# A change to a kernel

A Trainium2 kernel in raw Bass. Each change is traced through the code before it is run; then its result is given, and at the end why.

## The inputs

From the reference program:

~~~python
kernel_name = 'mk_decoder_postln_d1_seqx_r8_0ee990'
~~~

The reference program's inputs, by name, type and shape:

~~~text
x: float32 [8, 128, 128]
ctx_1024: float32 [8, 77, 128]
L0_attn_Wq: float32 [128, 128]
L0_attn_bq: float32 [128]
L0_attn_Wk: float32 [128, 128]
L0_attn_bk: float32 [128]
L0_attn_Wv: float32 [128, 128]
L0_attn_bv: float32 [128]
L0_attn_Wpos: float32 [128, 128]
L0_attn_Wout: float32 [128, 128]
L0_attn_bout: float32 [128]
L0_attn_u_bias: float32 [16, 8]
L0_attn_v_bias: float32 [16, 8]
L0_attn_ln_gamma: float32 [128]
L0_attn_ln_beta: float32 [128]
L0_ffn_Wr: float32 [128, 16]
L0_ffn_Wg: float32 [16, 128, 64]
L0_ffn_Wu: float32 [16, 128, 64]
L0_ffn_Wd: float32 [16, 64, 128]
L0_ffn_Sg: float32 [128, 128]
L0_ffn_Su: float32 [128, 128]
L0_ffn_Sd: float32 [128, 128]
~~~

## The kernel

This version passes the check below. Parts that the changes do not touch are left out, as marked.

~~~python
from contextlib import ExitStack
import concourse.bass as bass
from concourse import mybir
P = 128
ALU = mybir.AluOpType
ACT = mybir.ActivationFunctionType
AX = mybir.AxisListType.X
F32 = mybir.dt.float32
F32R = mybir.dt.float32r
F16 = mybir.dt.float16
BF16 = mybir.dt.bfloat16
U32 = mybir.dt.uint32
B, T, D = 8, 128, 128
S = 77
H, DH = 16, 8
E, F = 16, 64
HG = 4
NG = H // HG
PARTS = 4
POS = 2 * T
KPT = B * T + POS
CI = 16
NCH = T // CI
GL = 2
HF = NG // GL
UNITS = NCH * HF
SLOTS = 3
IH = 2
TI = T // IH
TM = B * T // P // IH
UH = UNITS // IH
UCOL = 2 * 512
BLK = 32
NBLK = UCOL // BLK
G = 2
GN = B // G
GT = GN * T
Q = 4
QN = B // Q
PAIRS = E // 2
HID = PAIRS + 1
EPS = 1e-5
VW = 2 * DH + 1
HW = 64
SC = DH ** -0.5
BIG = 1e30
SHARED = PAIRS
NK = G * HID
KEY_HI, KEY_LO, QUERY_HI, QUERY_LO = range(4)
JOBS = ([("table", 0, 0, 0), ("table", 0, 1, 0)]
        + [("query", 0, g, s) for g in (0, 1) for s in (0, 1)]
        + [("key", e, g, 0) for g in (0, 1) for e in (0, 1)]
        + [("query", 0, g, s) for g in (2, 3) for s in (0, 1)]
        + [("key", e, g, 0) for g in (2, 3) for e in (0, 1)]
        + [("query", 1, g, s) for g in range(4) for s in (0, 1)])
FIRST_JOBS, SECOND_JOBS = 10, 18
JOBS_DVE = [n for n in range(len(JOBS)) if (n % 2 == 1 if n < FIRST_JOBS else n % 4 == 1)]
JOBS_ACT = [n for n in range(len(JOBS)) if n not in JOBS_DVE]
CQ = TI // CI
PAIR_SLOTS = 3
def decoder_block(nc, x, ctx_n, ctx_t, w_proj, w_r, w_ffn, w_down, cols, rows, pos_emb, ident_d, sel_d, tie_d, out):
    es = ExitStack()
    with es:
        def sb(name, shape, dt):
            return es.enter_context(nc.sbuf_tensor(name, shape, dt))
        def sem(name):
            return es.enter_context(nc.semaphore(name))
        ps = es.enter_context(nc.psum_tensor("ps", [P, 8, 512], F32))
        x_sb = sb("x_sb", [P, B, D], F32)
# ... lines 70 to 75 left out
        ident = sb("ident", [P, P], F32)
        st = sb("st", [P, B, 6], F32)
        mv = sb("mv", [P, B, 2], F32)
        ve = sb("ve", [P, B], F32)
        half = sb("half", [P, B], F32)
        rstd = sb("rstd", [P, B], F32)
        xh = sb("xh", [P, B, D], F32)
        ctxv = xh[:, :, :].rearrange("p b (h d) -> p b h d", h=H)
        xnT = sb("xnT", [P, B * T], F32)
        x2T = xnT
        xnT_i = xnT[:, :].rearrange("p (b a i) -> p b a i", b=B, a=IH)
        qb = sb("qb", [P, 2], F32)
        kp_c = sb("kp_c", [P, 2, KPT], F16)
# ... lines 89 to 95 left out
        vp = sb("vp", [P, B, H, VW], F16)
# ... lines 97 to 100 left out
        ph = sb("ph", [P, IH, H, B, TI], F16)
        pl = sb("pl", [P, IH, H, B, TI], F16)
# ... lines 103 to 106 left out
        rec = sb("rec", [P, B, H], F32)
# ... lines 108 to 111 left out
        def per_tile(v):
            return v.rearrange("p (b c) -> p b c", b=B)
        q_c_f = q_c[:, :, :, :, :].rearrange("p a i s t -> p (a i s t)").bitcast(F32)
        z, x1 = (per_tile(q_c_f[:, n * B * D:(n + 1) * B * D]) for n in range(2))
        kp_c_f = kp_c[:, :, :].rearrange("p a t -> p (a t)").bitcast(F32)
        ct, p2 = (per_tile(kp_c_f[:, n * B * S:(n + 1) * B * S]) for n in range(2))
# ... lines 118 to 120 left out
        cn = sb("cn", [P, B, D], F32)[:, :, :]
        pr, key, s1, s2, cw, tie = (sb(n, [P, B, E], F32)[:, :, :] for n in ("pr", "key", "s1", "s2", "cw", "tie"))
        x2 = sb("x2", [P, B, D], F32)[:, :, :]
# ... lines 124 to 129 left out
        o_sb = per_tile(pl_f[:, 0:B * D])
        def unit(u):
            return ps[:, 2 * (u % SLOTS):2 * (u % SLOTS) + 2, :]
        def place_of(u):
            return CQ * (u // UH) + u % CQ, u // CQ % HF
        def batch_of(t, bl):
            return 2 * (t % TM) + bl
        def rows_of(bl):
            return slice(TI * bl, TI * (bl + 1))
        def pv_bank(t):
            return 6 if t < TM else 2 * (t % 2)
        def sems(*names):
            return [sem(n) for n in names]
        x_in = sems("x_in0", "x_in1")
        id_in, wp_in, pe_in, cl_in, rw_in, wf_in, wr_in = sems(
            "id_in", "wp_in", "pe_in", "cl_in", "rw_in", "wf_in", "wr_in")
        ctx_in, moe_in, out_done = sems("ctx_in", "moe_in", "out_done")
        cwT_zero, picks_set, copies_zero, copies_set, rep_ps, rep_act, rep_dve = sems(
            "cwT_zero", "picks_set", "copies_zero", "copies_set", "rep_ps", "rep_act", "rep_dve")
        q_in = [sem(f"q_in{n}") for n in range(PAIR_SLOTS)]
        dve_step, half_set, qd_zero, warm_set, consts_set = sems("dve_step", "half_set", "qd_zero", "warm_set", "consts_set")
        act_warm = sem("act_warm")
        var_ready, rstd_ready, xh_ready, xT_ps, xnT_ready, qb_ready = sems(
            "var_ready", "rstd_ready", "xh_ready", "xT_ps", "xnT_ready", "qb_ready")
        p_ps, k_ps, q_ps, v_ps, kp_hi, kp_lo, q_hi, q_lo = sems(
            "p_ps", "k_ps", "q_ps", "v_ps", "kp_hi", "kp_lo", "q_hi", "q_lo")
        v_hi, v_lo, wf_hi, wf_lo, xb_ready = sems("v_hi", "v_lo", "wf_hi", "wf_lo", "xb_ready")
        bvT_ps, bvT_ready, bias_ps, bias_ready = sems("bvT_ps", "bvT_ready", "bias_ps", "bias_ready")
        scores, shift_ready, shifted, p_f32, p_hi, p_lo = sems(
            "scores", "shift_ready", "shifted", "p_f32", "p_hi", "p_lo")
        pv_ps, ctxv_ready, ctxT_ps, ctxT_ready, y1_ps = sems("pv_ps", "ctxv_ready", "ctxT_ps", "ctxT_ready", "y1_ps")
        x1_ready, x1T_ps, x1T_ready, s2_ps, nm2_ready, p2_ready, p2T_ps, p2T_ready, o2_ps = sems(
            "x1_ready", "x1T_ps", "x1T_ready", "s2_ps", "nm2_ready", "p2_ready", "p2T_ps", "p2T_ready", "o2_ps")
        z_ready, ctxu_ready = sems("z_ready", "ctxu_ready")
        x2_ready, x2T_ps, x2h_ready, x2T_ready, x2l_ready = sems(
            "x2_ready", "x2T_ps", "x2h_ready", "x2T_ready", "x2l_ready")
        lg_ps, lg_ready, pr_ready, cw_ready, cwT_ps, cwT_hi, cwT_ready = sems(
            "lg_ps", "lg_ready", "pr_ready", "cw_ready", "cwT_ps", "cwT_hi", "cwT_ready")
        gate_ps, up_ps, th_ready, ga_ready, gu_ready, cwr_ps, cwr_ready, hid_ready, y_tile, o_ready = sems(
            "gate_ps", "up_ps", "th_ready", "ga_ready", "gu_ready", "cwr_ps", "cwr_ready", "hid_ready", "y_tile",
            "o_ready")
        def steps(text):
            return [(w.rstrip("0123456789"), int(w[len(w.rstrip("0123456789")):])) for w in text.split()]
        PE_STEPS = steps("""
            scores0 job10 job11 scores1 shift0 job12 job13 scores2 job14 shift1 job15 job16 job17 scores3 shift2
            query1 scores4 shift3 job18 job19 scores5 shift4 job20 job21 scores6 job22 shift5 job23 job24 scores7
            job25 shift6 value0 value1 scores8 shift7 scores9 shift8 scores10 shift9 pv0 scores11 shift10 pv1
            scores12 shift11 ctxT0 scores13 shift12 pv2 scores14 shift13 scores15 shift14 pv3 shift15 attn0
            warm1 warm6 ctxT1 warm1 attn1 norm0 warm1 cross0 warm1 pv4 probs0 pv5 norm1 pv6 mix0 cross1
            warm2 pv7 ctxT2 probs1 warm2 mix1 attn2 warm3 ctxT3 warm2 attn3 warm2 next0 warm6 next1 lg0 lg1
            gate_up0 norm2 norm3 cross2 cross3 gate_up1 gate_up2 probs2 down0 mix2 cwT0 gate_up3 probs3 cwr1
            gate_up4 cwr2 gate_up5 mix3 cwr3 down1 cwr4 down2 cwr5 down3 gate_up6 next2 cwr6 gate_up7 next3
            cwr7 gate_up8 lg2 lg3 down4 cwr8 gate_up9 down5 gate_up10 down6 cwT1 down7 gate_up11 cwr10 down8
            gate_up12 cwr11 gate_up13 down9 cwr12 down10 gate_up14 cwr13 down11 cwr14 gate_up15 down12
            gate_up16 cwr15 gate_up17 cwr16 down13 cwr17 down14 down15 down16 down17""")
        ACT_STEPS = steps("""
            job10 job11 shift0 job12 job14 shift1 job15 job16 shift2 query1 shift3 job18 job19 shift4 job20 job22
            shift5 job23 job24 shift6
            value0 value1 shift7 shift8 shift9 shift10 shift11 ctxT0
            shift12 shift13 shift14 shift15 ctxT1 norm0 cross0 probs0 norm1 cross1 ctxT2 probs1 ctxT3 next0
            next1 gate_up0 norm2 router0 norm3 cross2 gate_up1 gate_up2 probs2 cross3 cwT0 gate_up3 cwr1
            probs3 gate_up4 cwr2 cwr3 cwr4 gate_up5 cwr5 gate_up6 cwr6 next2 gate_up7 cwr7 gate_up8 next3
            router1 gate_up9 cwr8 gate_up10 cwT1 gate_up11 cwr10 gate_up12 gate_up13 cwr11 cwr12 gate_up14
            cwr13 gate_up15 cwr14 gate_up16 cwr15 gate_up17 cwr16 cwr17""")
        DVE_STEPS = steps("""
            scores0 scores1 job13 scores2 job17 scores3 query1 scores4 scores5 job21 scores6
            scores7 job25 value0 value1 scores8 scores9 scores10 pv0
            scores11 pv1 scores12 scores13 pv2 scores14 scores15 pv3 attn0 norm0 attn1 cross0 norm1 pv4 pv5
            pv6 cross1 mix0 pv7 mix1 next0 attn2 next1 attn3 router0 norm2 norm3 hidden0 cross2 cross3 pick0
            hidden1 cwT0 hidden2 hidden3 mix2 mix3 hidden4 next2 hidden5 next3 hidden6 hidden7 hidden8
            router1 pick1 hidden9 cwT1 hidden10 hidden11 y0 hidden12 hidden13 y1 o0 hidden14 o1 hidden15
            hidden16 hidden17 y2 y3 o2 o3""")
        POOL_STEPS = steps("""
            shift0 shift1 shift2 shift3 shift4 shift5 shift6 shift7 shift8 shift9 pv0 pv1 shift10 shift11
            shift12 pv2 shift13 pv3 shift14 attn0 shift15 attn1 pv4 pv5 mix0 pv6 pv7 mix1 rest0 attn2 rest1
            attn3 hidden1 hidden2 hidden3 mix2 hidden4 mix3 hidden5 rest2 hidden6 rest3 hidden7 hidden8
            hidden10 y0 hidden11 hidden12 y1 hidden13 hidden14 hidden15 hidden16 hidden17 y2 y3""")
        NORMS = [s for s in DVE_STEPS if s[0] in ("attn", "mix", "y")]
        def norm_no(stage, q):
            return Q + NORMS.index((stage, q))
        def mid(q):
            return 6 + q % 2
        def y_place(b):
            return (5, b * D) if b < GN else (6 + (b - GN) // QN, (b - GN) % QN * D)
        CW_BANK = 4
        WARM_BANK = 5
        def routed(k):
            return k % HID != 0
        def n_routed(k):
            return k - k // HID
        def job_bank(n):
            return (0, 1, 2, 5)[n % 4] if n < FIRST_JOBS else 6 + n % 2 if n < SECOND_JOBS else 7 - n % 2
        def wait_job(engine, n):
            mine, done = (JOBS_DVE, rep_dve) if n in JOBS_DVE else (JOBS_ACT, rep_act)
            engine.wait_ge(done, mine.index(n) + 1)
        def wait_jobs(engine, n):
            engine.wait_ge(rep_act, sum(m <= n for m in JOBS_ACT))
            engine.wait_ge(rep_dve, sum(m <= n for m in JOBS_DVE))
        def job_views(n):
            kind, part, g, s = JOBS[n]
            src = ps[:, job_bank(n), :]
            if kind == "table":
                return kp[:, 2 * g:2 * g + 2, B * T:KPT], src.rearrange("p (g t) -> p g t", g=2)
            if kind == "key":
                return kp[:, g, part * GT:(part + 1) * GT], src
            dst = q_dn[:, part, :, g, s, :]
            if s == 0:
                return dst.rearrange("p c (b i) -> p c b i", b=B), src.rearrange("p (b c i) -> p c b i", b=B, c=CQ)
            return dst.rearrange("p c (i b) -> p c i b", b=B), src.rearrange("p (b c i) -> p c i b", b=B, c=CQ)
        block = es.enter_context(nc.Block())
        @block.sync
        def _(sp):
            for g in range(G):
                sp.dma_start(x_sb[:, g * GN:(g + 1) * GN, :], x[:, g * GN:(g + 1) * GN, :]).then_inc(x_in[g], 16)
            sp.dma_start(rw[:, :, :], rows.partition_broadcast(P)).then_inc(rw_in, 16)
            sp.wait_ge(wp_in, 16)
            sp.dma_start(wf, w_ffn.rearrange("p (n c) -> p n c", c=P)).then_inc(wf_in, 16)
            sp.dma_start(wr[:, :], w_r).then_inc(wr_in, 16)
            def spread_q(pair):
                c, hf = place_of(2 * pair)
                ih, cq = divmod(c, CQ)
                slot = pair % PAIR_SLOTS
                if pair == 0:
                    sp.wait_ge(qd_zero, PAIR_SLOTS)
                if pair >= PAIR_SLOTS:
                    sp.wait_ge(scores, 2 * (pair - PAIR_SLOTS) + 2)
                last = max(n for n, job in enumerate(JOBS)
                           if job[0] == "query" and job[1] == ih and job[2] // GL == hf)
                wait_jobs(sp, last)
                for h in range(HG):
                    rows_h = slice(32 * h, 32 * h + 32)
                    sp.dma_start(qd[rows_h, slot, h].rearrange("p c g s t -> p c (g s t)"),
                                 q_dn[rows_h, ih, cq:cq + 2, GL * hf:GL * hf + GL].rearrange("p c g s t -> p c (g s t)")
                                 ).then_inc(q_in[slot], 16)
            for pair in range(UNITS // 2):
                spread_q(pair)
            sp.wait_ge(scores, UH)
            sp.dma_start(ct, ctx_t.rearrange("p (b s) -> p b s", b=B)).then_inc(ctx_in, 16)
            sp.dma_start(cn[0:S], ctx_n.rearrange("b s d -> s b d")).then_inc(ctx_in, 16)
            sp.dma_start(tie, tie_d.partition_broadcast(P)).then_inc(moe_in, 16)
            sp.wait_ge(p_lo, UNITS)
            sp.dma_start(sel[0:64], sel_d).then_inc(moe_in, 16)
            sp.dma_start(wd, w_down.rearrange("p (n c) -> p n c", c=D)).then_inc(moe_in, 16)
            for q in range(Q):
                sp.wait_ge(o_ready, q + 1)
                sp.dma_start(out[:, q * QN:(q + 1) * QN, :],
                             o_sb[:, q * QN:(q + 1) * QN, :]).then_inc(out_done, 16)
            sp.wait_ge(out_done, 16 * Q)
        @block.gpsimd
        def _(pool):
            nc.gpsimd.memset(half[:, :], -0.5).then_inc(half_set, 1)
            pool.wait_ge(half_set, 1)
            def power(n, q):
                pool.wait_ge(var_ready, n + 1)
                nc.gpsimd.tensor_tensor(rstd[:, q * QN:(q + 1) * QN], ve[:, q * QN:(q + 1) * QN],
                                        half[:, q * QN:(q + 1) * QN], ALU.pow).then_inc(rstd_ready, 1)
            nc.gpsimd.memset(copies[:, :, :, :].rearrange("p k g m -> p (k g m)").bitcast(U32), 0).then_inc(copies_zero, 1)
            nc.gpsimd.memset(qd[:, 0].rearrange("p h c g s t -> p (h c g s t)").bitcast(U32), 0).then_inc(qd_zero, 1)
            for q in range(Q):
                power(q, q)
            pool.wait_ge(xh_ready, Q)
            nc.gpsimd.memset(qd[:, 1].rearrange("p h c g s t -> p (h c g s t)").bitcast(U32), 0).then_inc(qd_zero, 1)
            pool.wait_ge(act_warm, 1)
            nc.gpsimd.memset(nm[:, :, :], 0.0).then_inc(consts_set, 1)
            nc.gpsimd.memset(i2[:, :], 0.0).then_inc(consts_set, 1)
            nc.gpsimd.memset(vp[:, :, :, VW - 1:VW], 1.0).then_inc(consts_set, 1)
            pool.wait_ge(consts_set, 3)
            pool.wait_ge(id_in, 16)
            for n in range(2):
                nc.gpsimd.tensor_copy(i2[n * BLK:(n + 1) * BLK, :], ident[0:BLK, 0:BLK]).then_inc(consts_set, 1)
                pool.wait_ge(consts_set, 4 + n)
            pool.wait_ge(wf_in, 16)
            nc.gpsimd.tensor_copy(wfh[:, :, :], wf).then_inc(wf_hi, 1)
            pool.wait_ge(wf_hi, 1)
            nc.gpsimd.tensor_tensor(wfl[:, :, :], wf, wfh[:, :, :].bitcast(F32), ALU.subtract).then_inc(wf_lo, 1)
# ... lines 305 to 309 left out
            def exp_rest(u):
                c, hf = place_of(u)
                pool.wait_ge(p_hi, u + 1)
                heads = slice(hf * GL * HG, (hf + 1) * GL * HG)
                ih, i0 = divmod(CI * c, TI)
                hi = ph[:, ih, heads, :, i0:i0 + CI].rearrange("p h b i -> p (h b) i")
                lo = pl[:, ih, heads, :, i0:i0 + CI].rearrange("p h b i -> p (h b) i")
                nc.gpsimd.tensor_tensor(lo, p32[:, u % 2, :].rearrange("p (n i) -> p n i", i=CI), hi,
                                        ALU.subtract).then_inc(p_lo, 1)
            def hidden(k):
                pool.wait_ge(gu_ready, k + 1)
                pool.wait_ge(cwr_ready, n_routed(k))
                if k >= 3:
                    pool.wait_ge(y_tile, GN * (k - 2))
                nc.gpsimd.tensor_tensor(hh[:, k % 3, :], gu[:, k % 3, :], cwr[:, k % 3, :], ALU.mult).then_inc(hid_ready, 1)
# ... lines 325 to 345 left out
        def _(act):
# ... lines 347 to 349 left out
            act.dma_start(wp[:, :, :], w_proj.rearrange("p (n c) -> p n c", n=5)).then_inc(wp_in, 16)
            def split_hi(dst, src, bias=0.0):
                return nc.scalar.activation(dst, src, ACT.Identity, bias=bias)
            act.wait_ge(warm_set, 1)
# ... lines 354 to 358 left out
            for kind, first in ((QUERY_HI, 0), (QUERY_LO, 1), (KEY_HI, 0), (KEY_LO, 2)):
                step = 2 if kind in (QUERY_HI, QUERY_LO) else 1
                nc.scalar.copy(copies[:, kind].rearrange("p g (h r d) -> p (g h) r d", r=PARTS, d=DH)
                               [:, :, first:first + step + 1:step, :],
                               picks[:, :, :, :].rearrange("p g h (o d) -> p (g h) o d", o=1)
                               .broadcast_to([P, NG * HG, 2, DH])).then_inc(copies_set, 1)
            act.wait_ge(cl_in, 16)
            for q in range(Q):
                act.wait_ge(xT_ps, q + 1)
                batches = slice(q % 2 * GN, (q % 2 + 1) * GN)
                nc.scalar.activation(xnT_i[:, batches, q // 2, :],
                                     ps[:, (0, 1, 7, 4)[q], 0:QN * T].rearrange("p (b i) -> p b i", i=TI), ACT.Identity,
                                     bias=cl[:, 5:6], scale=cl[:, 4:5]).then_inc(xnT_ready, 1)
                if q == 1:
                    act.wait_ge(p_ps, 1)
                    split_hi(kp_c[:, 0, B * T:KPT], ps[:, 2, 0:POS]).then_inc(kp_hi, 1)
            def q_heads(ih):
                act.wait_ge(q_ps, ih + 1)
                for s in range(2):
                    split_hi(q_c[:, 0, ih, s, :], ps[:, 5 + ih, :], qb[:, s:s + 1]).then_inc(q_hi, 1)
            def copy_out(n):
                act.wait_ge(rep_ps, n + 1)
                dst, src = job_views(n)
                nc.scalar.copy(dst, src).then_inc(rep_act, 1)
            act.wait_ge(qb_ready, 2)
            q_heads(0)
# ... lines 385 to 391 left out
            def value_heads(g):
                act.wait_ge(v_ps, g + 1)
                split_hi(vp[:, g * GN:(g + 1) * GN, :, 0:DH].rearrange("p b h d -> p (b h) d"),
                         ps[:, (7, 6)[g], :].rearrange("p (n d) -> p n d", d=DH)).then_inc(v_hi, 1)
# ... lines 396 to 409 left out
            def evacuate(dst, q, ready, done, parts=P):
                act.wait_ge(ready, q + 1)
                nc.scalar.copy(dst[0:parts, q * QN:(q + 1) * QN, :],
                               ps[0:parts, mid(q), 0:QN * T].rearrange("p (b t) -> p b t", b=QN)).then_inc(done, 1)
            for stage, n in ACT_STEPS:
# ... lines 415 to 419 left out
                elif stage == "query":
                    q_heads(1)
                elif stage == "value":
                    value_heads(n)
                elif stage == "ctxT":
                    evacuate(ctxT, n, ctxT_ps, ctxT_ready)
                elif stage == "norm":
                    evacuate(x1T, n, x1T_ps, x1T_ready)
                elif stage == "cross":
                    act.wait_ge(nm2_ready, n + 1)
                    for j in range(QN):
                        b = n * QN + j
                        nc.scalar.activation(p2[:, b, :], ps[:, mid(n), j * S:(j + 1) * S], ACT.Exp,
                                             bias=r8[:, 0, b:b + 1], accum_out=r8[:, 1, b:b + 1]).then_inc(p2_ready, 1)
                elif stage == "probs":
                    evacuate(p2T, n, p2T_ps, p2T_ready, parts=S)
# ... lines 436 to 457 left out
        def _(dve):
# ... lines 459 to 461 left out
            def link(ins):
                steps[0] += 1
                ins.then_inc(dve_step, 1)
                dve.wait_ge(dve_step, steps[0])
            def quarter(v, q):
                return v[:, q * QN:(q + 1) * QN]
            def group(v, g):
                return v[:, g * GN:(g + 1) * GN]
            def stats(src, q):
                for b in range(q * QN, (q + 1) * QN):
                    last = nc.vector.bn_stats(st[:, b, :], src[:, b, :])
                link(last)
                for b in range(q * QN, (q + 1) * QN):
                    last = nc.vector.bn_aggr(mv[:, b, :], st[:, b, :])
                link(last)
                nc.vector.tensor_scalar_add(quarter(ve, q), quarter(mv, q)[:, :, 1], EPS).then_inc(var_ready, 1)
            def norm(n, q, dst, src, ready):
                dve.wait_ge(rstd_ready, n + 1)
                for b in range(q * QN, (q + 1) * QN):
                    last = nc.vector.tensor_scalar(dst[:, b, :], src[:, b, :], mv[:, b, 0:1], rstd[:, b:b + 1],
                                                   ALU.subtract, ALU.mult)
                last.then_inc(ready, 1)
            for q in range(Q):
                dve.wait_ge(x_in[q // 2], 16)
                stats(x_sb, q)
                if q:
                    norm(q - 1, q - 1, xh, x_sb, xh_ready)
            norm(Q - 1, Q - 1, xh, x_sb, xh_ready)
            dve.wait_ge(cl_in, 16)
            for s in range(2):
                nc.vector.tensor_tensor(qb[:, s:s + 1], cl[:, 0:1], cl[:, 2 + s:3 + s], ALU.add).then_inc(qb_ready, 1)
            dve.wait_ge(kp_hi, 1)
            nc.vector.tensor_tensor(kp_c[:, 1, B * T:KPT], ps[:, 2, 0:POS], kp_c[:, 0, B * T:KPT],
                                    ALU.subtract).then_inc(kp_lo, 1)
            def q_rests(ih):
                dve.wait_ge(q_hi, 2 * ih + 2)
                for s in range(2):
                    nc.vector.scalar_tensor_tensor(out=q_c[:, 1, ih, s, :], in0=ps[:, 5 + ih, :],
                                                   scalar=qb[:, s:s + 1], in1=q_c[:, 0, ih, s, :],
                                                   op0=ALU.add, op1=ALU.subtract).then_inc(q_lo, 1)
            dve.wait_ge(qb_ready, 2)
            q_rests(0)
# ... lines 504 to 508 left out
            def copy_out(n):
                dve.wait_ge(rep_ps, n + 1)
                dst, src = job_views(n)
                nc.vector.tensor_copy(dst, src).then_inc(rep_dve, 1)
# ... lines 513 to 517 left out
            def value_rest(g):
                dve.wait_ge(v_hi, g + 1)
                nc.vector.tensor_tensor(group(vp, g)[:, :, :, DH:2 * DH].rearrange("p b h d -> p (b h) d"),
                                        ps[:, (7, 6)[g], :].rearrange("p (n d) -> p n d", d=DH),
                                        group(vp, g)[:, :, :, 0:DH].rearrange("p b h d -> p (b h) d"),
                                        ALU.subtract).then_inc(v_lo, 1)
            dve.wait_ge(consts_set, 5)
            def maxima(u):
# ... lines 526 to 539 left out
                link(nc.vector.tensor_reduce(nmx[:, m, :, 1], nm[0:BLK, m, :].rearrange("p (n o) -> p n o", o=1), AX,
                                             ALU.max, negate=True))
                with nc.allow_low_precision("the two parts of a maximum add up to it"):
                    nc.vector.tensor_reduce(nm[BLK:2 * BLK, m, :], nmx[:, m, :, :], AX, ALU.add).then_inc(shift_ready, 1)
            def attention_out(t):
                dve.wait_ge(pv_ps, t + 1)
                heads = ps[:, pv_bank(t):pv_bank(t) + 2, :].rearrange("p k (h w) -> p (k h) w", w=HW)
                for bl in range(2):
                    mine = heads[rows_of(bl), :, bl * VW:(bl + 1) * VW]
                    nc.vector.reciprocal(rec[rows_of(bl), t, :], mine[:, :, VW - 1])
                    last = nc.vector.tensor_reduce(ctxv[rows_of(bl), t],
                                                   mine[:, :, 0:2 * DH].rearrange("p h (k d) -> p h d k", k=2), AX, ALU.add)
                last.then_inc(ctxu_ready, 1)
            def spread(v, g):
                return r8[:, v, g * GN:(g + 1) * GN].rearrange("p (b o) -> p b o", o=1).broadcast_to([P, GN, E])
            def scalar_of(v, g):
                return r8[:, v, g * GN:(g + 1) * GN]
            def pick(g):
                dve.wait_ge(pr_ready, g + 1)
# ... lines 559 to 591 left out
            for stage, n in DVE_STEPS:
# ... lines 593 to 602 left out
                elif stage == "attn":
                    dve.wait_ge(xb_ready, 1)
                    dve.wait_ge(y1_ps, n + 1)
                    nc.vector.tensor_tensor(quarter(z, n), ps[:, mid(n), 0:QN * D].rearrange("p (b c) -> p b c", b=QN),
                                            quarter(x_sb, n), ALU.add).then_inc(z_ready, 1)
                    dve.wait_ge(z_ready, norm_no(stage, n) - Q + 1)
                    stats(z, n)
                elif stage == "norm":
                    norm(norm_no("attn", n), n, x1, z, x1_ready)
                elif stage == "cross":
                    dve.wait_ge(s2_ps, n + 1)
                    nc.vector.tensor_reduce(r8[:, 0, n * QN:(n + 1) * QN],
                                            ps[:, mid(n), 0:QN * S].rearrange("p (b s) -> p b s", b=QN), AX, ALU.max,
                                            negate=True).then_inc(nm2_ready, 1)
                elif stage == "mix":
                    dve.wait_ge(o2_ps, n + 1)
# ... lines 619 to 621 left out
                        last = nc.vector.scalar_tensor_tensor(out=z[:, b, :], in0=ps[:, mid(n), j * D:(j + 1) * D],
                                                              scalar=r8[:, 2, b:b + 1], in1=x1[:, b, :],
                                                              op0=ALU.mult, op1=ALU.add)
                    last.then_inc(z_ready, 1)
                    dve.wait_ge(z_ready, norm_no(stage, n) - Q + 1)
                    stats(z, n)
                elif stage == "next":
                    norm(norm_no("mix", n), n, x2, z, x2_ready)
                elif stage == "router":
                    dve.wait_ge(lg_ps, 2 * n + 2)
                    for q in (2 * n, 2 * n + 1):
                        logits = ps[:, mid(q), 0:QN * E].rearrange("p (b e) -> p b e", b=QN)
                        link(nc.vector.tensor_reduce(r8[:, 3, q * QN:(q + 1) * QN], logits, AX, ALU.max))
                        last = nc.vector.tensor_tensor(quarter(pr, q), logits,
# ... lines 636 to 641 left out
                elif stage == "cwT":
                    dve.wait_ge(cwT_hi, n + 1)
                    nc.vector.tensor_tensor(cwT[32:32 + E, n * GT:(n + 1) * GT], ps[0:E, 7, :],
                                            cwT[0:E, n * GT:(n + 1) * GT], ALU.subtract).then_inc(cwT_ready, 1)
                elif stage == "hidden":
                    hidden(n)
                elif stage == "y":
                    dve.wait_ge(y_tile, GN * (HID * (n // 2 + 1) - 1) + (QN if n == 2 else GN))
                    bank, col = y_place(n * QN)
                    nc.vector.tensor_tensor(quarter(z, n), ps[:, bank, col:col + QN * D]
                                            .rearrange("p (b c) -> p b c", b=QN), quarter(x2, n),
                                            ALU.add).then_inc(z_ready, 1)
                    dve.wait_ge(z_ready, norm_no(stage, n) - Q + 1)
                    stats(z, n)
                elif stage == "o":
                    norm(norm_no("y", n), n, o_sb, z, o_ready)
        @block.tensor
        def _(pe):
            def mm(o, w, r, start, stop):
                return nc.tensor.matmul(o, w, r, start=start, stop=stop, skip_group_check=True)
            pe.wait_ge(warm_set, 1)
            for n in range(12):
                mm(ps[:, 6, :], i_warm[:, 0:P], i_warm[:, :], True, True)
            pe.wait_ge(id_in, 16)
            for q in range(Q):
                pe.wait_ge(xh_ready, q + 1)
                for j in range(QN):
                    last = nc.tensor.transpose(ps[:, (0, 1, 7, 4)[q], j * T:(j + 1) * T], xh[:, q * QN + j, :], ident[:, :])
# ... lines 670 to 714 left out
            def value(g):
                if g == 0:
                    wait_job(pe, len(JOBS) - 2)
                else:
                    wait_job(pe, len(JOBS) - 1)
                for j in range(GN):
                    b = g * GN + j
                    last = mm(ps[:, (7, 6)[g], j * D:(j + 1) * D], xnT[:, b * T:(b + 1) * T], wp[:, 3, :], j == 0, True)
                last.then_inc(v_ps, 1)
# ... lines 724 to 737 left out
            def unit_shift(u):
                pe.wait_ge(shift_ready, u + 1)
                for n in range(NBLK):
                    last = mm(unit(u)[:, n // 16, (n % 16) * BLK:(n % 16 + 1) * BLK],
                              nm[:, u % 2, n:n + 1].to_broadcast([P, P]), i2[:, :], False, True)
                last.then_inc(shifted, 1)
            pe.wait_ge(consts_set, 5)
            def transposes(q, src, ready, count, done, parts=P):
                pe.wait_ge(ready, count)
                for j in range(QN):
                    last = nc.tensor.transpose(ps[0:parts, mid(q), j * T:(j + 1) * T], src(q * QN + j), ident[:, :])
                last.then_inc(done, 1)
            def products(q, width, pair, done):
                for j in range(QN):
                    w, r = pair(q * QN + j)
                    last = mm(ps[:, mid(q), j * width:(j + 1) * width], w, r, j == 0, True)
                last.then_inc(done, 1)
            def half_products(q, width, pair, done):
                for j in range(QN):
                    for bl in range(2):
                        w, r = pair(q * QN + j, bl)
                        last = mm(ps[rows_of(bl), mid(q), j * width:(j + 1) * width], w, r, j == 0, True)
                last.then_inc(done, 1)
            def attention(t):
                bs = slice(batch_of(t, 0), batch_of(t, 1) + 1)
                ih = t // TM
                for h in range(H):
                    m = (h % NG) * HG + h // NG
                    bank, col = pv_bank(t) + h // (H // 2), h % (H // 2) * HW
                    o = ps[:, bank, col:col + 2 * VW]
                    mm(o, ph[:, ih, m, bs, :].rearrange("p b i -> p (b i)"), vp[:, bs, h, :], col == 0, False)
                    last = mm(o, pl[:, ih, m, bs, :].rearrange("p b i -> p (b i)"), vp[:, bs, h, :], False, True)
                last.then_inc(pv_ps, 1)
            def tile_of(k):
                return k % HID - 1 if routed(k) else SHARED
            def tokens(k):
                return slice(k // HID * GT, (k // HID + 1) * GT)
            def gate_up(k):
                if k == 0:
                    pe.wait_ge(ctxu_ready, 2 * TM)
                if k % HID == 0:
                    pe.wait_ge(wf_lo, 1)
                    pe.wait_ge(x2l_ready, Q // 2 * (k // HID + 1))
                for part, bank, read, done in ((0, k % 2, ga_ready, gate_ps), (1, 2 + k % 2, gu_ready, up_ps)):
                    if k >= 2:
                        pe.wait_ge(read, k - 1)
                    w = 2 * tile_of(k) + part
                    mm(ps[:, bank, :], wfh[:, w, :], x2l[:, tokens(k)], True, False)
                    mm(ps[:, bank, :], wfl[:, w, :], x2h[:, tokens(k)], False, False)
                    mm(ps[:, bank, :], wfh[:, w, :], x2h[:, tokens(k)], False, True).then_inc(done, 1)
            read_by = {"ctxT": lambda q: (ctxT_ready, q + 1), "attn": lambda q: (z_ready, norm_no("attn", q) - Q + 1),
                       "norm": lambda q: (x1T_ready, q + 1), "cross": lambda q: (p2_ready, QN * (q + 1)),
                       "probs": lambda q: (p2T_ready, q + 1), "mix": lambda q: (z_ready, norm_no("mix", q) - Q + 1),
                       "next": lambda q: (x2T_ready, q + 1), "lg": lambda q: (lg_ready, q // 2 + 1)}
            reader = {bank: None for bank in range(8)}
            for stage, n in PE_STEPS:
                if stage == "pv":
                    for bank in (pv_bank(n), pv_bank(n) + 1):
                        if reader[bank]:
                            pe.wait_ge(*reader[bank])
                        reader[bank] = (ctxu_ready, n + 1)
                elif stage in read_by or stage == "cwT":
                    bank = 7 if stage == "cwT" else mid(n)
                    if reader[bank]:
                        pe.wait_ge(*reader[bank])
                    reader[bank] = (cwT_ready, n + 1) if stage == "cwT" else read_by[stage](n)
                if stage == "job":
                    copy_job(n)
                elif stage == "query":
                    wait_jobs(pe, SECOND_JOBS - 2)
                    mm(ps[:, 6, :], wp[:, 0, :], xnT_i[:, :, 1, :], True, True).then_inc(q_ps, 1)
                elif stage == "value":
                    value(n)
# ... lines 811 to 872 left out
def kernel(**inputs):
# ... lines 874 to 877 left out
    def a(name):
        return np.asarray(inputs[name])
    def grouped(w):
        return w.reshape((HG, NG, DH, -1)).transpose(0, 2, 1, 3).reshape(w.shape)
    L = "L0_attn_"
# ... lines 883 to 905 left out
    tie = np.tile((E - np.arange(E)).astype(np.float32), (1, B, 1))
# ... lines 907 to 913 left out
    for name, value in data.items():
        value = np.ascontiguousarray(value)
        arrays[f"in_{name}"] = value
        args.append(nc.dram_tensor(f"in_{name}", value.shape, mybir.dt.from_np(value.dtype), kind="ExternalInput").ap())
    out = nc.dram_tensor("out_0", (P, B, D), F32, kind="ExternalOutput").ap()
# ... lines 919 to 922 left out
~~~

## The check

Each version is built for the chip and then run in the instruction-level simulator with its race detector on. The run must end, and the outputs must be finite and agree with the reference within bounds. A version can fail by a data race, a semaphore race, a deadlock, NaN or inf, wrong values, a read of memory that it has not written, or a refusal by the build. The simulator fills memory that was never written with NaN and refuses most reads of bytes that still belong to an earlier tile. The race detector takes semaphore waits and drains, with what follows from them, as order. Queue order serves between TensorE's matmuls and transposes, except in the row-tile case below; on another engine it does not order a compute instruction's write after an earlier compute instruction's read, whatever the distance. It also counts as data races, when nothing orders them, two engines on one PSUM bank and 32-partition quadrant, reads included; two matmuls from different row tiles of one tiling mode into one bank and quadrant; and two Pool instructions in which different Q7 cores both read or both write the same 16 partitions, the cores being counted from each operand's start partition. A wait on an engine's compute instruction covers its earlier compute instructions. Most reads of SBUF or PSUM bytes last written under another tensor's name are refused, padding included.

## Change 1, to the kernel above

~~~diff
--- before.py
+++ after.py
@@ -41,7 +41,6 @@
 HID = PAIRS + 1
 EPS = 1e-5
 VW = 2 * DH + 1
-HW = 64
 SC = DH ** -0.5
 BIG = 1e30
 SHARED = PAIRS
@@ -54,7 +53,7 @@
         + [("key", e, g, 0) for g in (2, 3) for e in (0, 1)]
         + [("query", 1, g, s) for g in range(4) for s in (0, 1)])
 FIRST_JOBS, SECOND_JOBS = 10, 18
-JOBS_DVE = [n for n in range(len(JOBS)) if (n % 2 == 1 if n < FIRST_JOBS else n % 4 == 1)]
+JOBS_DVE = [n for n in range(len(JOBS)) if n < FIRST_JOBS and n % 2 == 1]
 JOBS_ACT = [n for n in range(len(JOBS)) if n not in JOBS_DVE]
 CQ = TI // CI
 PAIR_SLOTS = 3
@@ -79,6 +78,8 @@
         ve = sb("ve", [P, B], F32)
         half = sb("half", [P, B], F32)
         rstd = sb("rstd", [P, B], F32)
+        negm = sb("negm", [P, B], F32)
+        off = sb("off", [P, B], F32)
         xh = sb("xh", [P, B, D], F32)
         ctxv = xh[:, :, :].rearrange("p b (h d) -> p b h d", h=H)
         xnT = sb("xnT", [P, B * T], F32)
@@ -137,7 +138,7 @@
         def rows_of(bl):
             return slice(TI * bl, TI * (bl + 1))
         def pv_bank(t):
-            return 6 if t < TM else 2 * (t % 2)
+            return 6 + t % 2 if t < TM else (4, 5, 1, 3)[t - TM]
         def sems(*names):
             return [sem(n) for n in names]
         x_in = sems("x_in0", "x_in1")
@@ -149,6 +150,7 @@
         q_in = [sem(f"q_in{n}") for n in range(PAIR_SLOTS)]
         dve_step, half_set, qd_zero, warm_set, consts_set = sems("dve_step", "half_set", "qd_zero", "warm_set", "consts_set")
         act_warm = sem("act_warm")
+        negm_ready, off_ready = sems("negm_ready", "off_ready")
         var_ready, rstd_ready, xh_ready, xT_ps, xnT_ready, qb_ready = sems(
             "var_ready", "rstd_ready", "xh_ready", "xT_ps", "xnT_ready", "qb_ready")
         p_ps, k_ps, q_ps, v_ps, kp_hi, kp_lo, q_hi, q_lo = sems(
@@ -183,22 +185,21 @@
             gate_up12 cwr11 gate_up13 down9 cwr12 down10 gate_up14 cwr13 down11 cwr14 gate_up15 down12
             gate_up16 cwr15 gate_up17 cwr16 down13 cwr17 down14 down15 down16 down17""")
         ACT_STEPS = steps("""
-            job10 job11 shift0 job12 job14 shift1 job15 job16 shift2 query1 shift3 job18 job19 shift4 job20 job22
-            shift5 job23 job24 shift6
-            value0 value1 shift7 shift8 shift9 shift10 shift11 ctxT0
-            shift12 shift13 shift14 shift15 ctxT1 norm0 cross0 probs0 norm1 cross1 ctxT2 probs1 ctxT3 next0
-            next1 gate_up0 norm2 router0 norm3 cross2 gate_up1 gate_up2 probs2 cross3 cwT0 gate_up3 cwr1
-            probs3 gate_up4 cwr2 cwr3 cwr4 gate_up5 cwr5 gate_up6 cwr6 next2 gate_up7 cwr7 gate_up8 next3
-            router1 gate_up9 cwr8 gate_up10 cwT1 gate_up11 cwr10 gate_up12 gate_up13 cwr11 cwr12 gate_up14
-            cwr13 gate_up15 cwr14 gate_up16 cwr15 gate_up17 cwr16 cwr17""")
+            job10 job11 shift0 job12 job13 job14 shift1 job15 job16 job17 shift2 query1 shift3 job18 job19 shift4 job20 job21 job22
+            shift5 job23 job24 shift6 job25 value0 value1 shift7 shift8 shift9 shift10 shift11 ctxT0
+            shift12 shift13 shift14 shift15 ctxT1 attn0 norm0 cross0 probs0 attn1 norm1 cross1 ctxT2 probs1 mix0 ctxT3 mix1 next0
+            attn2 next1 attn3 gate_up0 norm2 router0 norm3 cross2 gate_up1 gate_up2 probs2 cross3 cwT0 gate_up3 cwr1
+            probs3 gate_up4 cwr2 cwr3 cwr4 gate_up5 cwr5 gate_up6 cwr6 mix2 next2 gate_up7 cwr7 gate_up8 mix3 next3
+            router1 gate_up9 cwr8 gate_up10 cwT1 gate_up11 cwr10 gate_up12 gate_up13 cwr11 y0 cwr12 gate_up14
+            cwr13 gate_up15 cwr14 y1 gate_up16 cwr15 gate_up17 cwr16 cwr17 y2 y3""")
         DVE_STEPS = steps("""
-            scores0 scores1 job13 scores2 job17 scores3 query1 scores4 scores5 job21 scores6
-            scores7 job25 value0 value1 scores8 scores9 scores10 pv0
-            scores11 pv1 scores12 scores13 pv2 scores14 scores15 pv3 attn0 norm0 attn1 cross0 norm1 pv4 pv5
-            pv6 cross1 mix0 pv7 mix1 next0 attn2 next1 attn3 router0 norm2 norm3 hidden0 cross2 cross3 pick0
-            hidden1 cwT0 hidden2 hidden3 mix2 mix3 hidden4 next2 hidden5 next3 hidden6 hidden7 hidden8
-            router1 pick1 hidden9 cwT1 hidden10 hidden11 y0 hidden12 hidden13 y1 o0 hidden14 o1 hidden15
-            hidden16 hidden17 y2 y3 o2 o3""")
+            scores0 scores1 scores2 scores3 query1 scores4 scores5 scores6
+            scores7 value0 value1 scores8 scores9 scores10 pv0
+            scores11 pv1 scores12 scores13 pv2 scores14 scores15 pv3 attn0 attn1 cross0 pv4 pv5
+            pv6 cross1 mix0 pv7 mix1 attn2 attn3 router0 hidden0 cross2 cross3 pick0
+            hidden1 cwT0 hidden2 hidden3 mix2 mix3 hidden4 hidden5 hidden6 hidden7 hidden8
+            router1 pick1 hidden9 cwT1 hidden10 hidden11 y0 hidden12 hidden13 y1 hidden14 hidden15
+            hidden16 hidden17 y2 y3""")
         POOL_STEPS = steps("""
             shift0 shift1 shift2 shift3 shift4 shift5 shift6 shift7 shift8 shift9 pv0 pv1 shift10 shift11
             shift12 pv2 shift13 pv3 shift14 attn0 shift15 attn1 pv4 pv5 mix0 pv6 pv7 mix1 rest0 attn2 rest1
@@ -263,9 +264,10 @@
                                  ).then_inc(q_in[slot], 16)
             for pair in range(UNITS // 2):
                 spread_q(pair)
-            sp.wait_ge(scores, UH)
-            sp.dma_start(ct, ctx_t.rearrange("p (b s) -> p b s", b=B)).then_inc(ctx_in, 16)
-            sp.dma_start(cn[0:S], ctx_n.rearrange("b s d -> s b d")).then_inc(ctx_in, 16)
+                if pair == UH // 2 + PAIR_SLOTS - 1:
+                    sp.wait_ge(scores, UH)
+                    sp.dma_start(ct, ctx_t.rearrange("p (b s) -> p b s", b=B)).then_inc(ctx_in, 16)
+                    sp.dma_start(cn[0:S], ctx_n.rearrange("b s d -> s b d")).then_inc(ctx_in, 16)
             sp.dma_start(tie, tie_d.partition_broadcast(P)).then_inc(moe_in, 16)
             sp.wait_ge(p_lo, UNITS)
             sp.dma_start(sel[0:64], sel_d).then_inc(moe_in, 16)
@@ -283,6 +285,10 @@
                 pool.wait_ge(var_ready, n + 1)
                 nc.gpsimd.tensor_tensor(rstd[:, q * QN:(q + 1) * QN], ve[:, q * QN:(q + 1) * QN],
                                         half[:, q * QN:(q + 1) * QN], ALU.pow).then_inc(rstd_ready, 1)
+                pool.wait_ge(rstd_ready, n + 1)
+                pool.wait_ge(negm_ready, n + 1)
+                nc.gpsimd.tensor_tensor(off[:, q * QN:(q + 1) * QN], negm[:, q * QN:(q + 1) * QN],
+                                        rstd[:, q * QN:(q + 1) * QN], ALU.mult).then_inc(off_ready, 1)
             nc.gpsimd.memset(copies[:, :, :, :].rearrange("p k g m -> p (k g m)").bitcast(U32), 0).then_inc(copies_zero, 1)
             nc.gpsimd.memset(qd[:, 0].rearrange("p h c g s t -> p (h c g s t)").bitcast(U32), 0).then_inc(qd_zero, 1)
             for q in range(Q):
@@ -363,7 +369,16 @@
                                picks[:, :, :, :].rearrange("p g h (o d) -> p (g h) o d", o=1)
                                .broadcast_to([P, NG * HG, 2, DH])).then_inc(copies_set, 1)
             act.wait_ge(cl_in, 16)
+            def norm(n, q, dst, src, ready):
+                act.wait_ge(off_ready, n + 1)
+                for b in range(q * QN, (q + 1) * QN):
+                    last = nc.scalar.activation(dst[:, b, :], src[:, b, :], ACT.Identity, bias=off[:, b:b + 1],
+                                                scale=rstd[:, b:b + 1])
+                last.then_inc(ready, 1)
+            norm(0, 0, xh, x_sb, xh_ready)
             for q in range(Q):
+                if q + 1 < Q:
+                    norm(q + 1, q + 1, xh, x_sb, xh_ready)
                 act.wait_ge(xT_ps, q + 1)
                 batches = slice(q % 2 * GN, (q % 2 + 1) * GN)
                 nc.scalar.activation(xnT_i[:, batches, q // 2, :],
@@ -423,8 +438,14 @@
                     value_heads(n)
                 elif stage == "ctxT":
                     evacuate(ctxT, n, ctxT_ps, ctxT_ready)
+                elif stage == "attn":
+                    norm(norm_no("attn", n), n, x1, z, x1_ready)
                 elif stage == "norm":
                     evacuate(x1T, n, x1T_ps, x1T_ready)
+                elif stage == "mix":
+                    norm(norm_no("mix", n), n, x2, z, x2_ready)
+                elif stage == "y":
+                    norm(norm_no("y", n), n, o_sb, z, o_ready)
                 elif stage == "cross":
                     act.wait_ge(nm2_ready, n + 1)
                     for j in range(QN):
@@ -475,18 +496,10 @@
                     last = nc.vector.bn_aggr(mv[:, b, :], st[:, b, :])
                 link(last)
                 nc.vector.tensor_scalar_add(quarter(ve, q), quarter(mv, q)[:, :, 1], EPS).then_inc(var_ready, 1)
-            def norm(n, q, dst, src, ready):
-                dve.wait_ge(rstd_ready, n + 1)
-                for b in range(q * QN, (q + 1) * QN):
-                    last = nc.vector.tensor_scalar(dst[:, b, :], src[:, b, :], mv[:, b, 0:1], rstd[:, b:b + 1],
-                                                   ALU.subtract, ALU.mult)
-                last.then_inc(ready, 1)
+                nc.vector.tensor_scalar(quarter(negm, q), quarter(mv, q)[:, :, 0], -1.0, None, ALU.mult).then_inc(negm_ready, 1)
             for q in range(Q):
                 dve.wait_ge(x_in[q // 2], 16)
                 stats(x_sb, q)
-                if q:
-                    norm(q - 1, q - 1, xh, x_sb, xh_ready)
-            norm(Q - 1, Q - 1, xh, x_sb, xh_ready)
             dve.wait_ge(cl_in, 16)
             for s in range(2):
                 nc.vector.tensor_tensor(qb[:, s:s + 1], cl[:, 0:1], cl[:, 2 + s:3 + s], ALU.add).then_inc(qb_ready, 1)
@@ -543,13 +556,10 @@
                     nc.vector.tensor_reduce(nm[BLK:2 * BLK, m, :], nmx[:, m, :, :], AX, ALU.add).then_inc(shift_ready, 1)
             def attention_out(t):
                 dve.wait_ge(pv_ps, t + 1)
-                heads = ps[:, pv_bank(t):pv_bank(t) + 2, :].rearrange("p k (h w) -> p (k h) w", w=HW)
-                for bl in range(2):
-                    mine = heads[rows_of(bl), :, bl * VW:(bl + 1) * VW]
-                    nc.vector.reciprocal(rec[rows_of(bl), t, :], mine[:, :, VW - 1])
-                    last = nc.vector.tensor_reduce(ctxv[rows_of(bl), t],
-                                                   mine[:, :, 0:2 * DH].rearrange("p h (k d) -> p h d k", k=2), AX, ALU.add)
-                last.then_inc(ctxu_ready, 1)
+                heads = ps[:, pv_bank(t), 0:H * VW].rearrange("p (h w) -> p h w", w=VW)
+                nc.vector.reciprocal(rec[:, t, :], heads[:, :, VW - 1])
+                nc.vector.tensor_reduce(ctxv[:, t], heads[:, :, 0:2 * DH].rearrange("p h (k d) -> p h d k", k=2), AX,
+                                        ALU.add).then_inc(ctxu_ready, 1)
             def spread(v, g):
                 return r8[:, v, g * GN:(g + 1) * GN].rearrange("p (b o) -> p b o", o=1).broadcast_to([P, GN, E])
             def scalar_of(v, g):
@@ -607,8 +617,6 @@
                                             quarter(x_sb, n), ALU.add).then_inc(z_ready, 1)
                     dve.wait_ge(z_ready, norm_no(stage, n) - Q + 1)
                     stats(z, n)
-                elif stage == "norm":
-                    norm(norm_no("attn", n), n, x1, z, x1_ready)
                 elif stage == "cross":
                     dve.wait_ge(s2_ps, n + 1)
                     nc.vector.tensor_reduce(r8[:, 0, n * QN:(n + 1) * QN],
@@ -625,8 +633,6 @@
                     last.then_inc(z_ready, 1)
                     dve.wait_ge(z_ready, norm_no(stage, n) - Q + 1)
                     stats(z, n)
-                elif stage == "next":
-                    norm(norm_no("mix", n), n, x2, z, x2_ready)
                 elif stage == "router":
                     dve.wait_ge(lg_ps, 2 * n + 2)
                     for q in (2 * n, 2 * n + 1):
@@ -653,8 +659,6 @@
                                             ALU.add).then_inc(z_ready, 1)
                     dve.wait_ge(z_ready, norm_no(stage, n) - Q + 1)
                     stats(z, n)
-                elif stage == "o":
-                    norm(norm_no("y", n), n, o_sb, z, o_ready)
         @block.tensor
         def _(pe):
             def mm(o, w, r, start, stop):
@@ -759,21 +763,21 @@
                         last = mm(ps[rows_of(bl), mid(q), j * width:(j + 1) * width], w, r, j == 0, True)
                 last.then_inc(done, 1)
             def attention(t):
-                bs = slice(batch_of(t, 0), batch_of(t, 1) + 1)
                 ih = t // TM
                 for h in range(H):
                     m = (h % NG) * HG + h // NG
-                    bank, col = pv_bank(t) + h // (H // 2), h % (H // 2) * HW
-                    o = ps[:, bank, col:col + 2 * VW]
-                    mm(o, ph[:, ih, m, bs, :].rearrange("p b i -> p (b i)"), vp[:, bs, h, :], col == 0, False)
-                    last = mm(o, pl[:, ih, m, bs, :].rearrange("p b i -> p (b i)"), vp[:, bs, h, :], False, True)
+                    for part, stop in ((ph, False), (pl, True)):
+                        for bl in range(2):
+                            b = batch_of(t, bl)
+                            last = mm(ps[rows_of(bl), pv_bank(t), h * VW:(h + 1) * VW], part[:, ih, m, b, :], vp[:, b, h, :],
+                                      h == 0 and not stop, stop)
                 last.then_inc(pv_ps, 1)
             def tile_of(k):
                 return k % HID - 1 if routed(k) else SHARED
             def tokens(k):
                 return slice(k // HID * GT, (k // HID + 1) * GT)
             def gate_up(k):
-                if k == 0:
+                if k == 1:
                     pe.wait_ge(ctxu_ready, 2 * TM)
                 if k % HID == 0:
                     pe.wait_ge(wf_lo, 1)
@@ -792,10 +796,9 @@
             reader = {bank: None for bank in range(8)}
             for stage, n in PE_STEPS:
                 if stage == "pv":
-                    for bank in (pv_bank(n), pv_bank(n) + 1):
-                        if reader[bank]:
-                            pe.wait_ge(*reader[bank])
-                        reader[bank] = (ctxu_ready, n + 1)
+                    if reader[pv_bank(n)]:
+                        pe.wait_ge(*reader[pv_bank(n)])
+                    reader[pv_bank(n)] = (ctxu_ready, n + 1)
                 elif stage in read_by or stage == "cwT":
                     bank = 7 if stage == "cwT" else mid(n)
                     if reader[bank]:
~~~

### Trace

1. Diff hunks, in order.
- `HW` is removed. `JOBS_DVE` keeps only the odd jobs below 10, so 13, 17, 21 and 25 go to ACT.
- `negm` and `off`, [128, 8] F32 each, are added, with semaphores `negm_ready` and `off_ready`.
- `pv_bank` becomes 6, 7, 6, 7 for t = 0..3 and 4, 5, 1, 3 for t = 4..7. Each tile now uses one bank, not two.
- `ACT_STEPS` gains the four jobs and attn/mix/y. `DVE_STEPS` loses norm/next/o and the four jobs. `PE_STEPS` is unchanged.
- The `ct` and `cn` loads move inside the pair loop, after pair 6.
- Pool `power` also forms `off = negm * rstd`.
- `norm` moves from DVE to ACT, and `stats` writes `negm`.
- `attention_out` reads one bank over all 128 partitions.
- `attention` writes 64-row column tiles. The `gate_up` wait moves from k = 0 to k = 1. The pv reader bookkeeping covers one bank.

2. Jobs. PE runs `job12 job13 scores2 job14`, and ACT runs `job12 job13 job14 shift1`, so job 14 in bank 6 follows the copy of job 12. The last is job 25: PE runs `scores7 job25 shift6 value0 value1`, ACT runs `shift6 job25 value0`. ACT's shift6 needs PE's shift6, which does not need the copy of job 25; `value(1)` waits for that copy, and ACT reaches it before `value0`. There is no cycle here. `wait_job` computes its counts from the changed lists. `copy_job` is left out.

3. Normalization. Does ACT read `off` before it is written? `stats` writes `ve`, then `negm`, after `link(last)` has waited for `bn_aggr`. Pool waits `var_ready`, writes `rstd`, waits `rstd_ready` and `negm_ready` at n + 1, then writes `off`. ACT waits `off_ready` at n + 1. For n = 0 all values are 1; for n = 3 they are 4. DVE, Pool and ACT all have the order attn0, attn1, mix0, mix1, attn2, attn3, mix2, mix3, y0..y3, so the counts agree up to n = 15. `scale=rstd[:, b:b + 1]` and `bias=off[:, b:b + 1]` are [P, 1] operands, which the Trainium skill's ScalarE page allows; the result is (x - mean) * rstd.

4. Reuse of `ve`, `mv` and `negm`. DVE no longer waits on `rstd_ready`. Does attn0 overwrite quarter 0 while Pool reads it? DVE attn0 waits `y1_ps`; PE had waited `xh_ready`; ACT raised it after `off_ready`; Pool raised that after its reads. The chain orders the rewrite. For mix0, `o2_ps` depends on x1, which ACT writes after `off_ready`. For y0, `y_tile` depends on x2 likewise. The reads of `x1` and `x2` on DVE are covered by the same chains.

5. Startup. ACT runs norm(0), then norm(1) before waiting `xT_ps` 1, through norm(3). PE needs `xh_ready` q + 1, always issued first. Pool's `pool.wait_ge(xh_ready, Q)` comes after its four `power` calls, so it does not block what ACT needs. ACT's `xh` writes precede the `ctxv` writes into the same tensor through `pv_ps`.

6. Context load. UH // 2 + PAIR_SLOTS - 1 = 4 + 3 - 1 = 6, below 8 pairs, so the branch runs once. `spread_q(6)` has already waited scores >= 2 * 3 + 2 = 8, and `wait_ge(scores, UH)` also asks 8. The key jobs that read `kp_c`, the last being job 17, precede scores3 on PE, so `ct` overwrites it safely.

7. `attention`. H * VW = 16 * 17 = 272 columns, within 512. For h = 0, part `ph`, start is set for bl = 0 (partitions 0-63) and bl = 1 (64-127). The Trainium skill's PSUM page says the start clears the bank on the quadrants written, so the second does not clear the first. `pl` then accumulates; h = 1 to 15 start on clear bits and overwrite, then accumulate. The tiles share all 128 rows and differ only in columns, so no row-tile conflict arises. `heads` in `attention_out` matches this layout, its summed axis k pairing columns d and DH + d.

8. Banks for t < 4. pv0 takes 6, ctxT0 takes mid(0) = 6 after `ctxu_ready` 1, and pv2 takes 6 after `ctxT_ready` 1. pv1 and pv3 take 7, pv3 after `ctxu_ready` 2. attn0 in 6 waits `ctxu_ready` 3, ctxT1 in 7 waits 4. These close.

9. Banks for t >= 4 against `gate_up`. gate_up0 writes banks 0 and 2, which no pv now holds. gate_up1 writes 1 and 3, held by pv6 and pv7, and now waits `ctxu_ready` 8. `CW_BANK` 4 is first used by cwr1 after gate_up1, and `y_place` bank 5 by down0 after gate_up2. Both are behind that wait.

10. Bank 5 has another named user: `WARM_BANK = 5`, which the diff does not alter. PE runs `pv4 probs0 pv5 norm1 pv6 mix0 cross1 warm2 pv7 ctxT2 probs1 warm2`. Previously pv5 used banks 2 and 3, so bank 5 was free. Is DVE's pv5 read finished before the first warm2? The loop stores `reader[5] = (ctxu_ready, 6)`, but a warm step enters neither the "pv" branch nor the `stage in read_by or stage == "cwT"` branch, so the printed code never waits on it there.

11. Could something between pv5 and warm2 imply that read? norm1 needs x1 from ACT attn1, which rests on DVE attn1, before DVE pv4. pv6 in bank 1 finds `reader[1]` None. mix0 waits `p2T_ready` 1, resting on DVE cross0, also before pv4. cross1 waits `x1T_ready` 2. None rests on DVE pv5, whose order is `cross0 pv4 pv5 pv6 cross1`. PE can reach warm2 while DVE has yet to read bank 5. The body of the warm branch is left out, so its target is taken from the constant's name, and a guard there is not visible.

12. Consequence. A warm matmul into bank 5 would write a bank and quadrant that DVE's `reciprocal` and `tensor_reduce` read with no order. The Trainium skill's PSUM page warns that such an access collides even at different columns, so a narrower warm output would not help. Later wrong values are possible, but the unordered accesses come first.

13. Remaining: SBUF grows by 64 bytes per partition, and the new Pool multiply stays in SBUF. The forecast is a PSUM race between the warm matmuls and DVE's read of pv5 in bank 5; the uncertainty is the left-out warm branch.

Verdict before the run: it fails with a data race (chance of passing: 27 in 100).

### Result

The version failed with a data race.

~~~text
PsumBankConflict: PSUM bank conflict (core 0): PE WRITE(ps) and the earlier DVE READ(ps) both use PSUM bank 5, partitions 0-31, and nothing orders them: the earlier instruction is DVE instruction #198 and engine PE is only synchronized with DVE instructions through #194.
Prior Instruction I-1042 : DVE TensorReduce out=[dt.float32@xh_set+640:[[1024, 128], [1, 128]]] in=[dt.float32@ps_set+2560:[[4096, 128], [17, 16], [1, 8], [8, 2]]] op=AluOpType.add axis=AxisListType.X  update:S[ctxu_ready]++1
Current Instruction I-3367 :  PE Matmult wait:S[p_hi]>=15 out=[dt.float32@ps_set+2560:[[4096, 128], [1, 512]]] in=[dt.bfloat16@i_warm_set:[[512, 128], [1, 512]], dt.bfloat16@i_warm_set:[[512, 128], [1, 128]]] start_tensor_calc=True stop_tensor_calc=True tile_size=(128, 128) tile_position=(0, 0) 
~~~

## Trying a fix

Steps 10 and 11 found it: I-1042, DVE #198, is pv5's `tensor_reduce` at 2560 = 5 * 512; I-3367 writes `i_warm` products there, with PE synchronized only through #194. A warm step needs `reader[WARM_BANK]`. Separately, ACT places `mix2` and `mix3` too late.

~~~diff
--- before.py
+++ after.py
@@ -190,5 +190,5 @@
             shift12 shift13 shift14 shift15 ctxT1 attn0 norm0 cross0 probs0 attn1 norm1 cross1 ctxT2 probs1 mix0 ctxT3 mix1 next0
             attn2 next1 attn3 gate_up0 norm2 router0 norm3 cross2 gate_up1 gate_up2 probs2 cross3 cwT0 gate_up3 cwr1
-            probs3 gate_up4 cwr2 cwr3 cwr4 gate_up5 cwr5 gate_up6 cwr6 mix2 next2 gate_up7 cwr7 gate_up8 mix3 next3
+            probs3 gate_up4 cwr2 cwr3 cwr4 gate_up5 cwr5 gate_up6 mix2 cwr6 next2 gate_up7 mix3 cwr7 gate_up8 next3
             router1 gate_up9 cwr8 gate_up10 cwT1 gate_up11 cwr10 gate_up12 gate_up13 cwr11 y0 cwr12 gate_up14
             cwr13 gate_up15 cwr14 y1 gate_up16 cwr15 gate_up17 cwr16 cwr17 y2 y3""")
@@ -805,4 +805,6 @@
                         pe.wait_ge(*reader[bank])
                     reader[bank] = (cwT_ready, n + 1) if stage == "cwT" else read_by[stage](n)
+                elif stage == "warm" and reader[WARM_BANK]:
+                    pe.wait_ge(*reader[WARM_BANK])
                 if stage == "job":
                     copy_job(n)
~~~

Warm steps after pv5 wait for `ctxu_ready` 6, which DVE reaches without them. The second edit breaks a likely hidden cycle: PE `next2` precedes `cwr6`, yet ACT formed x2 in `mix2` after `cwr6`; `next3`, `cwr7` and `mix3` repeat it. The moved norms need only DVE and Pool work after `hidden3` and `hidden4`. Left-out branches and later unexecuted stages remain the risk. Chance of passing: 80 in 100.

The patched version passed the check.

The run confirms that the wait on `reader[WARM_BANK]` ends the conflict. It cures the fault by holding the first `warm2` until DVE's pv5 read is done. The `mix2`/`mix3` move guessed at left-out branches, and no run tested it alone. "need only DVE and Pool work" is false: DVE's mix also waits for PE through `o2_ps`. The patched version was not run on a chip.

## Why change 1 failed

The PSUM rule named in step 12 decides the case: a PE write and a DVE read in one bank and quadrant need order between them, because the hardware does not arbitrate. On a chip the collision could give wrong results or end with an error, and the write can also destroy unread context. In the starting kernel `2 * (t % 2)` put pv5 in banks 2 and 3, so the warm steps had bank 5 to themselves then.

The trace in hindsight. Steps 10 and 11 decided it and hold: bank 5 has a second user in the warm steps, and nothing between pv5 and the first `warm2` implies DVE's read. Step 10 took the warm target from the constant's name because its branch is left out; the message confirms bank 5, and the `p_hi` wait printed there covers unit 14, not pv5. Step 12's later wrong values were not seen in a run. The trace did not compare the new places of `mix2` and `mix3` on ACT with PE's `next2 cwr6` and `next3 cwr7`. The likely cycle there rests on left-out bodies; the first run stopped before those steps, and the patched version passed with the order already changed.

To carry over. When a change moves a PSUM accumulator to another bank, list every other user of that bank, including filler matmuls whose results nobody uses, and check that each later writer is ordered after the accumulator's reader, by its own wait or by what earlier waits imply. A wait table keyed by bank protects only the steps that consult it and those ordered after them.
